# A change to a kernel

A Trainium2 kernel in raw Bass. Each change is traced through the code before it is run; then its result is given, and at the end why.

## The inputs

The reference program's inputs, by name, type and shape:

~~~text
x: float32 [8, 256, 512]
fside_S2_0: float32 [256]
ctx_2048: float32 [8, 256, 512]
L0_attn_w_qkv: float32 [1536, 512]
L0_attn_w_proj: float32 [512, 512]
L0_xattn_k: float32 [32, 512]
L0_ffn_gate: float32 [8, 512]
L0_ffn_expert_bias: float32 [8]
L0_ffn_w1: float32 [8, 256, 512]
L0_ffn_w2: float32 [8, 512, 256]
L0_ffn_w3: float32 [8, 256, 512]
L0_ffn_shared_w1: float32 [256, 512]
L0_ffn_shared_w2: float32 [512, 256]
L0_ffn_shared_w3: float32 [256, 512]
~~~

## The kernel

This version passes the check below. Parts that the changes do not touch are left out, as marked.

~~~python
from contextlib import ExitStack
import concourse.bass as bass
from concourse import mybir
from concourse.alu_op_type import AluOpType as ALU
F32 = mybir.dt.float32
F32R = mybir.dt.float32r
BF16 = mybir.dt.bfloat16
U32 = mybir.dt.uint32
I32 = mybir.dt.int32
ACT = mybir.ActivationFunctionType
AX = mybir.AxisListType
P = 128
B, N, D = 8, 256, 512
HEADS, DH = 16, 32
SCALE = float(DH) ** -0.5
MASKED = -9.0e15
FH, FI = 32, 8
E_N, HID = 8, 256
TOK = B * N
TILES = TOK // P
TB = N // P
C = D // P
HG, G = 4, 4
# ... lines 24 to 27 left out
CB = C * B
GT = 4
KB = 1024
GROUPS = TILES // GT
# ... lines 32 to 39 stand in the diff
class Steps:
    def __init__(self, engine, sem, per):
        self.engine, self.sem, self.per = engine, sem, per
    def begin(self, round_):
        self.base, self.k = round_ * self.per, 0
# ... lines 45 to 47 left out
    def wait(self, apart=None):
        self.engine.wait_ge(self.sem, self.base + self.k)
        if apart is not None:
            self.engine.sem_inc(apart, 1)
# ... lines 52 to 55 left out
        self.engine, self.sem, self.k = engine, sem, 0
# ... lines 57 to 88 left out
def decoder_layer(nc, x, skip, ctx_t, wqkv_t, wproj_t, kpad, gate_t, ebias, w13_t, w2_t, sw13_t, sw2_t, out):
    stack = ExitStack()
    with stack:
        base = -(-nc.sbuf_base // 128) * 128
        def at(name, kb, shape, dt):
            return nc.alloc_sbuf_tensor_at(name, shape, dt, offset=base + int(kb * KB))
        def sem(name):
            return stack.enter_context(nc.semaphore(name))
        ctxT = at("ctxT", 0, [P, C, TOK], F32)
        x1 = at("x1", 32, [P, TILES, D], F32)
        x1T = at("x1T", 64, [P, C, TOK], F32)
        convT = at("convT", 96, [P, C, TOK], F32)
# ... lines 101 to 125 left out
        identb = at("identb", 200.5, [P, P], BF16)
# ... lines 127 to 155 left out
        sw13h = at("sw13h", 64, [P, C, 2 * HID], F32R)
        sw13 = at("sw13", 72, [P, C, 2 * HID], F32)
        sw13l = at("sw13l", 72, [P, C, 2 * HID], F32R)
# ... lines 159 to 172 stand in the diff
        biased, top8, idxf, onehot = part(GT * E_N), part(GT * E_N), part(TOP * GT), part(TOP * GT * E_N)
# ... lines 174 to 181 stand in the diff
        exptab = at("exptab", 205.5, [P, 40], I32)
        earlier_ones = at("earlier_ones", 205.75, [P, P], BF16)
        onesb = at("onesb", 206, [P, P], BF16)
        iota8 = at("iota8", 206.25, [P, E_N], F32)
        iota_region = at("iota_region", 206.28125, [P, E_N], F32)
# ... lines 187 to 198 stand in the diff
        over, n_tiles, upto, n_upto = tab[:, 0:128], tab[:, 128:136], tab[:, 136:200], tab[:, 200:208]
        done8, done_n = tab[:, 208:208 + SLOTS * E_N], tab[:, 528:528 + SLOTS * E_N]
        expert, gone, within = tab[:, 848:848 + SLOTS], tab[:, 888:888 + SLOTS], tab[:, 928:928 + SLOTS]
# ... lines 202 to 208 stand in the diff
        def bank_bf(i):
            return ps[:, i, :].bitcast(BF16)
# ... lines 211 to 222 left out
            "qk_ready", "v_ready", "scores_ready", "negmax_ready", "probs_ready"))
        pT_ready, pv_done, rowsum_used, attnT_copied, aT_ready = (sem(n) for n in (
# ... lines 225 to 232 stand in the diff
        kv_ready, kvh_ready, kvl_dve, kvl_pool, conv_ready, prod_ready, red_ready, filtered = (sem(n) for n in (
            "kv_ready", "kvh_ready", "kvl_dve", "kvl_pool", "conv_ready", "prod_ready", "red_ready", "filtered"))
# ... lines 235 to 237 left out
        tables_made, table_step = sem("tables_made"), sem("table_step")
        cT_ready, cres_ready, cvar_ready, crstd_ready, cnmr_ready, x2_ready = (sem(n) for n in (
            "cT_ready", "cres_ready", "cvar_ready", "crstd_ready", "cnmr_ready", "x2_ready"))
        x2T_ready, x2T_copied, x2Th_copied, x2Tl_ready, sw13h_ready, sw13l_ready = (sem(n) for n in (
# ... lines 242 to 266 stand in the diff
            return bank_bf(s % 2)[:, 0:D]
        def up_bank(s):
            return bank(2 + s % 3)
        def down_bank(s):
            return bank(5 + s % 2)
        def sum_bank(pos):
            return bank(pos % 4 if pos < EARLY else 4 + (pos - EARLY + 3) % 4)
        WORK, OUT = (4, 5, 7), 6
        first_order = work_order({}, {**FRONT, 1: [("sum", 1)]})
        order, last_order = work_order(TAIL, FRONT), work_order(TAIL, {})
# ... lines 277 to 296 left out
        def filter_cols(buf, h):
            return buf[:, :, :].rearrange("p c (b t) -> p (c b) t", b=B)[:, :, ds(h * FI, FI)]
        def over_j(a):
# ... lines 300 to 305 stand in the diff
            xv = x.rearrange("(t p) d -> p t d", p=P)
            sp.dma_start(x1[:, 0:TB, :], xv[:, 0:TB, :]).then_inc(x_first, 16)
            for c in range(C):
                sp.dma_start(wstage[:, c, :], wqkv_t[c * P:(c + 1) * P, :]).then_inc(w_in[c], 16)
            sp.dma_start(kf[:, :], kpad[:, ZPAD - P + 1:ZPAD + D]).then_inc(k_in, 16)
            sp.dma_start(pstage[:, :, :], wproj_t.rearrange("(c p) o -> p c o", p=P)).then_inc(p_in, 16)
            sp.dma_start(x1[:, TB:TILES, :], xv[:, TB:TILES, :]).then_inc(x_rest, 16)
            sp.dma_start(ctxT[:, :, :], ctx_t.rearrange("(c p) t -> p c t", p=P)).then_inc(ctx_in, 16)
            sp.dma_start(skipb[:, :], bass.AP(skip.tensor, skip.offset, [[0, P], [1, FH * FI]])).then_inc(skip_in, 16)
            sp.wait_ge(kh_ready, 1)
            sp.dma_start(k_dram[:, 0, :], kfh[:, :].bitcast(F32)).then_inc(k_stored, 16)
            sp.wait_ge(kl_ready, 1)
            sp.dma_start(k_dram[:, 1, :], kfl[:, :].bitcast(F32)).then_inc(k_stored, 16)
            sp.wait_ge(k_stored, 32)
            row = D + P - 1
            sp.dma_start(toep_dram, bass.AP(k_dram.tensor, k_dram.offset + P - 1,
# ... lines 322 to 329 stand in the diff
            sp.dma_start(sw13[:, :, :], sw13_t.rearrange("(c p) o -> p c o", p=P)).then_inc(sw_in, 16)
            sp.dma_start(sw2[:, :, :], sw2_t.rearrange("(c p) o -> p c o", p=P)).then_inc(sw_in, 16)
# ... lines 332 to 359 stand in the diff
        def _(pool):
            nc.gpsimd.memset(ident[:, :], 0.0).then_inc(const_step, 1)
# ... lines 362 to 365 left out
            nc.gpsimd.affine_select(out=ident[:, :], in_=ident[:, :], compare_op=ALU.not_equal, fill=1.0,
                                    base=0, pattern=[[-1, P]], channel_multiplier=1).then_inc(const_step, 1)
            nc.gpsimd.affine_select(out=mask[:, :], in_=mask[:, :], compare_op=ALU.is_ge, fill=MASKED,
                                    base=0, pattern=[[-1, P]], channel_multiplier=1).then_inc(const_step, 1)
            pool.wait_ge(const_step, 6)
            nc.gpsimd.tensor_copy(identb[:, :], ident[:, :]).then_inc(consts_ready, 1)
# ... lines 372 to 375 left out
            def skip_term(j, w):
                for t in range(TB):
                    pool.wait_ge(w_free[w.side("x1T", t)], w.after("x1T", t))
                cols = ds(j * N, N)
# ... lines 380 to 431 left out
            def add_filter(h, s):
                if isinstance(h, int) and h == 0:
                    pool.wait_ge(skip_ready, B + 1)
                pool.wait_ge(red_ready, h + 1)
                pool.sem_inc(pool_waited, 1)
                nc.gpsimd.tensor_tensor(filter_cols(convT, h), filter_cols(convT, h), red[:, s, :, :],
                                        ALU.add).then_inc(conv_ready, 1)
# ... lines 439 to 465 left out
            nc.gpsimd.tensor_copy(onesb[:, :], ones[:, :]).then_inc(tables_made, 1)
            nc.gpsimd.memset(earlier_ones[:, :], 1.0).then_inc(table_step, 1)
            nc.gpsimd.memset(lower8[:, :, :], 1.0).then_inc(table_step, 1)
# ... lines 469 to 474 stand in the diff
            nc.gpsimd.affine_select(out=lower8[:, :, :], in_=lower8[:, :, :], compare_op=ALU.is_ge, fill=0.0,
                                    base=0, pattern=[[1, E_N], [-1, E_N]], channel_multiplier=0).then_inc(tables_made, 1)
# ... lines 477 to 483 stand in the diff
                nc.gpsimd.tensor_tensor(crstd[g % 2], cvare[g % 2], half.to_broadcast([P, GT]),
                                        ALU.pow).then_inc(crstd_ready, 1)
            def lower_x2T(g):
                pool.wait_ge(logits_ready, g + 1)
                pool.wait_ge(x2Th_copied, g * GT + GT)
                for c in range(C):
                    nc.gpsimd.tensor_tensor(x2Tl[g % 2][:, c, :], x2T[g % 2][:, c, :],
# ... lines 491 to 504 stand in the diff
            load_experts(w2, w2_t, 0, E_N, w2_in)
# ... lines 506 to 537 stand in the diff
                act.wait_ge(w_in[c], 16)
# ... lines 539 to 542 left out
            def round_weights(n):
                act.wait_ge(wrounded, n + 1)
                if n < 3:
                    cols = slice(n * D, (n + 1) * D)
                    nc.scalar.activation(wqkv[:, :, cols], wstage[:, :, cols], ACT.Copy,
                                         bias=-MAGIC).then_inc(wq_ready, 1)
                else:
                    nc.scalar.activation(wproj[:, :, :], pstage[:, :, :], ACT.Copy, bias=-MAGIC).then_inc(wq_ready, 1)
# ... lines 551 to 656 left out
            act.wait_ge(xn_ready, B + 1)
            nc.scalar.activation(x1[:, (B - 1) * TB:B * TB, :], xn[:, :, :], ACT.Copy).then_inc(x1_stored, 1)
# ... lines 659 to 662 left out
            for c in (0, 2):
                nc.scalar.activation(sw13h[:, c:c + 2, :], sw13[:, c:c + 2, :], ACT.Copy).then_inc(sw13h_ready, 1)
            def normalise2(g):
                act.wait_ge(cnmr_ready, g + 1)
                for i in range(GT):
                    row = x1[:, ORDER[g * GT + i], :]
                    nc.scalar.activation(row, row, ACT.Identity, bias=cnmr[g % 2][:, i:i + 1],
# ... lines 670 to 679 stand in the diff
            def gates(g):
# ... lines 681 to 715 stand in the diff
                    act.wait_ge(h_ready, s - 2)
                nc.scalar.activation(silu[:, s % 3, :], up_bank(s)[:, 0:HID], ACT.Silu).then_inc(silu_ready, 1)
# ... lines 718 to 724 stand in the diff
                    slot_silu(s)
# ... lines 726 to 736 left out
        def _(dve):
# ... lines 738 to 958 left out
            def reduce_filter(h, s, more):
                if not (isinstance(h, int) and h == 0):
                    dve.wait_ge(red_ready, h)
                dve.wait_ge(filtered, h + 1)
                nc.vector.tensor_tensor(
                    prod[:, :].rearrange("p (n j i) -> p n j i", n=CB, i=FI),
                    ps[:, s * C:(s + 1) * C, :].rearrange("p c (b j i) -> p (c b) j i", b=B, i=FI),
                    over_i(filter_cols(ctxT, h)), ALU.mult).then_inc(prod_ready, 1)
                dve.wait_ge(prod_ready, h + 1)
                if not (isinstance(h, int) and h < 2):
                    dve.wait_ge(conv_ready, h - 1)
                nc.vector.reduce_sum(red[:, s, :, :], prod[:, :].rearrange("p (n j i) -> p n j i", n=CB, i=FI),
                                     axis=AX.X).then_inc(red_ready, 1)
                if more:
                    low_parts(h + 2, s)
            def last_skip_term(t):
                n = B - 1 + t + 1
                cols, per = slice((B - 1) * N + t * P, (B - 1) * N + (t + 1) * P), P // FI
# ... lines 977 to 985 left out
                nc.vector.reduce_sum(sums, convT[:, :, cols].rearrange("p c (h i) -> p c h i", i=FI),
                                     axis=AX.X).then_inc(wskip_ready, 1)
                dve.wait_ge(wskip_ready, n)
                nc.vector.tensor_tensor(convT[:, :, cols].rearrange("p c (h i) -> p c h i", i=FI),
                                        ctxT[:, :, cols].rearrange("p c (h i) -> p c h i", i=FI),
                                        sums.unsqueeze(3).to_broadcast([P, C, per, FI]),
                                        ALU.mult).then_inc(skip_ready, 1)
# ... lines 993 to 996 left out
            dve.wait_ge(x1_stored, B)
            for h in range(2):
                reduce_filter(h, h, True)
# ... lines 1000 to 1015 stand in the diff
                fr.wait()
# ... lines 1017 to 1019 left out
                nc.vector.tensor_scalar(cvare[g % 2], cmv[g % 2].rearrange("p (t k) -> p t k", k=2)[:, :, 1], LN_EPS, None,
                                        ALU.add).then_inc(cvar_ready, 1)
            def shift2(g):
                dve.wait_ge(crstd_ready, g + 1)
                nc.vector.scalar_tensor_tensor(cnmr[g % 2], cmv[g % 2].rearrange("p (t k) -> p t k", k=2)[:, :, 0], -1.0,
                                               crstd[g % 2], ALU.mult, ALU.mult).then_inc(cnmr_ready, 1)
            def by_expert(a, n):
                return a.rearrange("p (n e) -> p n e", n=n)
            def choose(g):
                dve.wait_ge(gates_ready, g + 1)
# ... lines 1030 to 1032 left out
                for i in range(GT):
                    cols = slice(i * E_N, (i + 1) * E_N)
                    fr.done(nc.vector.max(top8[:, cols], biased[:, cols]))
                fr.wait()
                for i in range(GT):
                    cols = slice(i * E_N, (i + 1) * E_N)
# ... lines 1039 to 1052 left out
                with nc.allow_low_precision("counts up to 4, exact in bf16"):
                    nc.vector.reduce_sum(chosen_sum[:, g, :], chosen[:, g, :].rearrange("p (i e) -> p e i", i=GT),
                                         axis=AX.X).then_inc(chosen_ready, 1)
                nc.vector.reduce_sum(weight[:, g * TOP * GT:(g + 1) * TOP * GT], by_expert(picked, TOP * GT),
                                     axis=AX.X).then_inc(weight_ready, 1)
            def place(g):
                dve.wait_ge(weight_ready, g + 1)
                dve.wait_ge(rank_ready, g + 1)
                cols = slice(g * GT * E_N, (g + 1) * GT * E_N)
                fr.done(nc.vector.tensor_tensor(by_expert(slot8, GT), by_expert(bank(RANK)[:, cols], GT),
                                                iota_region[:, :].unsqueeze(1).to_broadcast([P, GT, E_N]), ALU.add))
                fr.wait()
                fr.done(nc.vector.tensor_tensor(picked.rearrange("p (k n) -> p k n", k=TOP),
                                                onehot.rearrange("p (k n) -> p k n", k=TOP),
                                                slot8.unsqueeze(1).to_broadcast([P, TOP, GT * E_N]), ALU.mult))
                fr.wait()
                fr.done(nc.vector.reduce_sum(slotf, by_expert(picked, TOP * GT), axis=AX.X))
# ... lines 1070 to 1078 stand in the diff
                fr.done(nc.vector.tensor_tensor(by_expert(over, E_N), counts.unsqueeze(2).to_broadcast([P, E_N, REGION]),
                                                iota_tile[:, :].unsqueeze(1).to_broadcast([P, E_N, REGION]), ALU.is_gt))
                fr.wait()
                fr.done(nc.vector.reduce_sum(n_tiles, by_expert(over, E_N), axis=AX.X))
# ... lines 1083 to 1095 left out
                nc.vector.tensor_scalar(exptab[:, 0:SLOTS], expert, E_N - 1.0, None, ALU.min).then_inc(schedule_ready, 1)
# ... lines 1097 to 1100 left out
                nc.vector.scalar_tensor_tensor(rowtab[:, 0:SLOTS], expert, float(REGION), within, ALU.mult,
                                               ALU.add).then_inc(schedule_ready, 1)
# ... lines 1103 to 1128 stand in the diff
                    dve.wait_ge(up_ready, s - 1)
                nc.vector.tensor_copy(xsT[:, s % 2, :, :], xsT_bank(s).rearrange("p (c n) -> p c n",
                                                                                c=C)).then_inc(xsT_copied, 1)
            def hidden(s):
                dve.wait_ge(silu_ready, s + 1)
                if s >= 3:
# ... lines 1135 to 1144 stand in the diff
                if pos >= 4:
                    dve.wait_ge(out_ready, pos - 3)
                nc.vector.tensor_tensor(y2[:, pos % 4, :], sum_bank(pos), x1[:, ORDER[pos], :],
                                        ALU.add).then_inc(y2_ready, 1)
# ... lines 1149 to 1153 left out
                nc.vector.tensor_scalar(yvare[pos % 4], ymv[pos % 4][:, 1:2], LN_EPS, None, ALU.add).then_inc(yvar_ready, 1)
            def shift3(pos):
                dve.wait_ge(yrstd_ready, pos + 1)
                nc.vector.scalar_tensor_tensor(ynmr[pos % 4], ymv[pos % 4][:, 0:1], -1.0, yrstd[pos % 4], ALU.mult,
                                               ALU.mult).then_inc(ynmr_ready, 1)
# ... lines 1159 to 1164 left out
        def _(pe):
# ... lines 1166 to 1366 left out
            with pe.Fori(1, FH // 4) as r:
# ... lines 1368 to 1388 stand in the diff
                if g > 0:
                    pe.wait_ge(gates_ready, g)
                for i in range(GT):
                    pe.wait_ge(x2T_copied, g * GT + i + 1)
                    for c in range(C):
                        col = (g * GT + i) * E_N
                        last = nc.tensor.matmul(bank(LOGITS)[:, col:col + E_N], x2T[g % 2][:, c, i * P:(i + 1) * P],
# ... lines 1396 to 1417 stand in the diff
            def rank(g):
                pe.wait_ge(chosen_ready, g + 1)
                n = GT * E_N
                out = bank(RANK)[:, g * n:(g + 1) * n]
                nc.tensor.matmul(out, earlier_ones[:, :], chosen[:, g, :], start=True, stop=False)
                for j in range(GT - 1):
                    last = nc.tensor.matmul(out[:, (j + 1) * E_N:].rearrange("p (i e) -> p i e", e=E_N), onesb[:, :],
                                     chosen[:, g, j * E_N:(j + 1) * E_N].unsqueeze(1).to_broadcast(
                                         [P, GT - 1 - j, E_N]), start=False, stop=g == 0 and j == GT - 2)
                for j in range(g):
                    last = nc.tensor.matmul(out.rearrange("p (i e) -> p i e", e=E_N), onesb[:, :],
                                     chosen_sum[:, j, :].unsqueeze(1).to_broadcast([P, GT, E_N]), start=False,
                                     stop=j == g - 1)
                if g == GROUPS - 1:
                    for j in range(GROUPS):
# ... lines 1433 to 1487 stand in the diff
                for hc in range(2 * HID // P):
                    for c in range(C):
                        last = nc.tensor.matmul(up_bank(s)[:, hc * P:(hc + 1) * P],
# ... lines 1491 to 1493 left out
            def down(s):
                pe.wait_ge(h_ready, s + 1)
                if s >= 2:
                    pe.wait_ge(y_ready, s - 1)
# ... lines 1498 to 1510 left out
            def shared_down(pos):
                if pos == EARLY + 2:
                    pe.wait_ge(y_ready, SLOTS)
                if pos >= EARLY + 4:
                    pe.wait_ge(y2_ready, pos - 3)
                for hc in range(2):
# ... lines 1517 to 1527 stand in the diff
            for pos in range(EARLY, EARLY + AHEAD):
                shared_down(pos)
            for pos in range(TILES):
# ... lines 1531 to 1565 left out
~~~

## The check

Each version is built for the chip and then run in the instruction-level simulator with its race detector on. The run must end, and the outputs must be finite and agree with the reference within bounds. A version can fail by a data race, a semaphore race, a deadlock, NaN or inf, wrong values, a read of memory that it has not written, or a refusal by the build. The simulator fills memory that was never written with NaN and refuses most reads of bytes that still belong to an earlier tile.

## Change 1, to the kernel above

~~~diff
--- before.py
+++ after.py
@@ -32,8 +32,10 @@
 TOP = 2
 REGION = TOK // P
 SLOTS = TOP * TILES + E_N - 1
-REGIONS = E_N * REGION + E_N - 1
-ZPAD = D // 2
+REGIONS = E_N * REGION + E_N
+ROW = D // 2 + 1
+ZPAD = ROW
+RING = 12
 ORDER = [b * TB + half for half in range(TB) for b in range(B)]
 def ds(i, n):
     return bass.ds(i, n)
@@ -159,14 +161,15 @@
         sw2 = at("sw2", 80, [P, HID // P, D], F32)
         gate = at("gate", 84, [P, C, E_N], F32)
         biasb = at("biasb", 84.125, [P, E_N], F32)
-        csmall = at("csmall", 84.25, [P, 672], F32)
-        xrow = at("xrow", 87, [P, GT * TOP, D], BF16)
+        csmall = at("csmall", 84.25, [P, 500], F32)
+        xrow_a = at("xrow_a", 86.625, [P, 9, 2 * ROW], BF16)
+        xrow_b = at("xrow_b", 196, [P, RING - 9, 2 * ROW], BF16)
         hsT = at("hsT", 176, [P, 2, TOK], F32)
-        sig = at("sig", 192, [P, 2, 2, GT * P], F32)
+        sig = at("sig", 192, [P, 2, GT * P], F32)
         used = [0]
         def part(n):
             used[0] += n
-            assert used[0] <= 672
+            assert used[0] <= 500
             return csmall[:, used[0] - n:used[0]]
         cstats, cmv, cvare, crstd, cnmr = ([part(n) for a in range(2)] for n in (6 * GT, 2 * GT, GT, GT, GT))
         scores = [part(GT * E_N) for a in range(2)]
@@ -174,8 +177,8 @@
         picked, slot8, slotf = part(TOP * GT * E_N), part(GT * E_N), part(TOP * GT)
         weight = part(GROUPS * TOP * GT)
         ystats, ymv, yvare, yrstd, ynmr = ([part(n) for a in range(4)] for n in (6, 2, 1, 1, 1))
-        chosen = at("chosen", 86.875 - 0.3125, [P, GROUPS, GT * E_N], BF16)
-        chosen_sum = at("chosen_sum", 86.8125, [P, GROUPS, E_N], BF16)
+        chosen = at("chosen", 86.25, [P, GROUPS, GT * E_N], BF16)
+        chosen_sum = at("chosen_sum", 86.5, [P, GROUPS, E_N], BF16)
         idx8 = at("idx8", 205, [P, GT * E_N], U32)
         slots = at("slots", 205.125, [P, GROUPS * TOP * GT], U32)
         rowtab = at("rowtab", 205.25, [P, 40], I32)
@@ -187,12 +190,15 @@
         iota_tile = at("iota_tile", 206.3125, [P, REGION], F32)
         iota_slot = at("iota_slot", 206.375, [P, SLOTS], F32)
         lower8 = at("lower8", 206.5625, [P, E_N, E_N], F32)
-        slot_x = at("slot_x", 96, [P, 4, D], BF16)
-        xsT = at("xsT", 100, [P, 2, C, P], BF16)
-        silu = at("silu", 102, [P, 3, HID], F32)
-        hT = at("hT", 105, [P, 3, 2, P], BF16)
-        slot_y = at("slot_y", 107, [P, 4, D], BF16)
-        yg = at("yg", 112, [P, 4, TOP, D], BF16)
+        slot_x = at("slot_x", 96, [P, 8, 2 * ROW], BF16)
+        xsT = at("xsT", 105, [P, 2, C, P], BF16)
+        silu = at("silu", 107, [P, 3, HID], F32)
+        hT = at("hT", 110, [P, 3, 2, P], BF16)
+        slot_y = at("slot_y", 112, [P, 4, D], BF16)
+        yg = at("yg", 96, [P, 8, TOP, D], BF16)
+        dest = at("dest", 202.8125, [P, GROUPS * GT * TOP], F32)
+        spare_row = at("spare_row", 202.9375, [P, 1], F32)
+        spare, y_row = at("spare", 86.5625, [P, 8], F32), at("y_row", 86.59375, [P, 8], U32)
         y2 = at("y2", 0, [P, 4, D], F32)
         orow = at("orow", 120, [P, 4, D], F32)
         tab = at("tab", 120, [P, 1024], F32)
@@ -202,7 +208,8 @@
         k_dram = nc.dram_tensor("k_dram", (FH, 2, P - 1 + D), F32, kind="Internal").ap()
         toep_dram = nc.dram_tensor("toep_dram", (2 * FH, P, D), F32, kind="Internal").ap()
         diag_dram = nc.dram_tensor("diag_dram", (FH, P, P), F32, kind="Internal").ap()
-        slot_dram = nc.dram_tensor("slot_dram", (REGIONS, P, D // 2), F32, kind="Internal").ap()
+        slot_dram = nc.dram_tensor("slot_dram", (REGIONS, P, ROW), F32, kind="Internal").ap()
+        y_dram = nc.dram_tensor("y_dram", (1 + TOP * TOK + P, D // 2), F32, kind="Internal").ap()
         ps = stack.enter_context(nc.psum_tensor("ps", [P, 8, 512], F32))
         def bank(i):
             return ps[:, i, :]
@@ -225,8 +232,8 @@
             "pT_ready", "pv_done", "rowsum_used", "attnT_copied", "aT_ready"))
         ostep, oq_ready, oqT_ready, proj_ready = (sem(n) for n in (
             "ostep", "oq_ready", "oqT_ready", "proj_ready"))
-        resid_ready, lstep, var_ready, rstd_ready, xn_ready, x1T_ready, x1_stored = (sem(n) for n in (
-            "resid_ready", "lstep", "var_ready", "rstd_ready", "xn_ready", "x1T_ready", "x1_stored"))
+        lstep, var_ready, rstd_ready, xn_ready, x1T_ready, x1_stored = (sem(n) for n in (
+            "lstep", "var_ready", "rstd_ready", "xn_ready", "x1T_ready", "x1_stored"))
         diag_made = sem("diag_made")
         toep_in = [sem("toep_in0"), sem("toep_in1")]
         k_in, kh_ready, kl_ready, k_stored = (sem(n) for n in ("k_in", "kh_ready", "kl_ready", "k_stored"))
@@ -242,25 +249,33 @@
             "x2T_ready", "x2T_copied", "x2Th_copied", "x2Tl_ready", "sw13h_ready", "sw13l_ready"))
         logits_ready, gates_ready, chosen_ready, weight_ready, rank_ready, slots_ready = (sem(n) for n in (
             "logits_ready", "gates_ready", "chosen_ready", "weight_ready", "rank_ready", "slots_ready"))
-        sh_a_ready, sh_silu, sh_b_ready, hs_ready = (sem(n) for n in ("sh_a_ready", "sh_silu", "sh_b_ready", "hs_ready"))
-        rows_ready, scattered, xs_zeroed, schedule_ready = (sem(n) for n in (
-            "rows_ready", "scattered", "xs_zeroed", "schedule_ready"))
-        xs_in = [sem("xs_in%d" % a) for a in range(4)]
+        sh_a_ready, sh_sig, sh_silu, sh_b_ready, hs_ready = (sem(n) for n in (
+            "sh_a_ready", "sh_sig", "sh_silu", "sh_b_ready", "hs_ready"))
+        rows_ready, dest_ready, xs_zeroed, schedule_ready, y_row_step, y_row_ready = (sem(n) for n in (
+            "rows_ready", "dest_ready", "xs_zeroed", "schedule_ready", "y_row_step", "y_row_ready"))
+        scattered = [sem("scattered%d" % a) for a in range(RING // TOP)]
+        rows_in = [sem("rows_in%d" % a) for a in range(8)]
         xsT_ready, xsT_copied, up_ready, silu_ready, h_ready, down_ready, y_ready = (sem(n) for n in (
             "xsT_ready", "xsT_copied", "up_ready", "silu_ready", "h_ready", "down_ready", "y_ready"))
-        ys_stored = [sem("ys_stored%d" % a) for a in range(4)]
-        yg_in = [sem("yg_in%d" % a) for a in range(4)]
+        ys_placed = [sem("ys_placed%d" % a) for a in range(4)]
         sum_ready, y2_ready, yvar_ready, yrstd_ready, ynmr_ready, out_ready = (sem(n) for n in (
             "sum_ready", "y2_ready", "yvar_ready", "yrstd_ready", "ynmr_ready", "out_ready"))
         stored = [sem("stored%d" % a) for a in range(4)]
         early_ready, early_added = sem("early_ready"), sem("early_added")
         front_step, dve_waited, pool_waited = sem("front_step"), sem("dve_waited"), sem("pool_waited")
         W13_EARLY = 4
-        def conv_bank(pos):
-            return bank(pos % 2)
-        def x2T_bank(pos):
-            return bank(2 + pos % 2)
-        SHARED_A, SHARED_B, LOGITS, RANK = 4, 5, 6, 7
+        def front_use(pos, second):
+            return pos // GT * 2 * GT + (GT if second else 0) + pos % GT
+        def front_bank(pos, second):
+            return bank(front_use(pos, second) % 3)
+        def shared_bank(g, hc, w):
+            return bank(3 + (4 * g + 2 * hc + w) % 3)
+        def xrow(n):
+            n %= RING
+            return xrow_a[:, n, :] if n < 9 else xrow_b[:, n - 9, :]
+        def early_bank(pos):
+            return bank((0, 1, 2, LOGITS)[pos % 4])
+        LOGITS, RANK = 6, 7
         EARLY = 6
         COUNTS = GROUPS * GT * E_N
         def xsT_bank(s):
@@ -300,6 +315,12 @@
             return a.unsqueeze(3).to_broadcast([P, a.shape[1], FI, FI])
         def over_i(a):
             return a.unsqueeze(2).to_broadcast([P, a.shape[1], FI, FI])
+        def loaded(engine, table, most):
+            values = []
+            for at_ in range(0, SLOTS, 13):
+                values += nc.values_load_multi_w_load_instructions(table[:, at_:at_ + 13], engines=[engine], min_val=0,
+                                                                   max_val=most)[1]
+            return values
         block = stack.enter_context(nc.Block())
         @block.sync
         def _(sp):
@@ -322,8 +343,9 @@
                                             [[row, 2 * FH], [-1, P], [1, D]])).then_inc(toep_made, 16)
             sp.dma_start(diag_dram, bass.AP(kpad.tensor, kpad.offset + ZPAD,
                                             [[D + ZPAD, FH], [-1, P], [1, P]])).then_inc(diag_made, 16)
-            sp.dma_start(slot_dram.rearrange("r p d -> (r p) d"),
-                         bass.AP(kpad.tensor, kpad.offset, [[0, REGIONS * P], [1, ZPAD]])).then_inc(xs_zeroed, 16)
+            sp.dma_start(slot_dram.rearrange("r p d -> (r p) d").rearrange("(a h) d -> a h d", h=FH),
+                         bass.AP(kpad.tensor, kpad.offset, [[0, REGIONS * P // FH], [D + ZPAD, FH],
+                                                            [1, ROW]])).then_inc(xs_zeroed, 16)
             sp.wait_ge(toep_made, 16)
             sp.wait_ge(diag_made, 16)
             sp.wait_ge(kv_ready, 2 * FH)
@@ -332,28 +354,32 @@
             sp.dma_start(gate[:, :, :], gate_t.rearrange("(c p) e -> p c e", p=P)).then_inc(gate_in, 16)
             sp.dma_start(biasb[:, :], bass.AP(ebias.tensor, ebias.offset, [[0, P], [1, E_N]])).then_inc(gate_in, 16)
             sp.wait_ge(schedule_ready, 2)
-            sp.wait_ge(scattered, 16 * TOP * TILES)
-            rows = []
-            def load_slots(s):
-                rows.append(nc.sync.value_load(rowtab[0:1, s:s + 1], min_val=0, max_val=REGIONS - 1))
-                if s >= 4:
-                    sp.wait_ge(xsT_ready, s - 3)
-                sp.dma_start(slot_x[:, s % 4, :].bitcast(F32),
-                             slot_dram[ds(rows[s], 1)].rearrange("r p d -> p (r d)")).then_inc(xs_in[s % 4], 16)
-            def store_slots(s):
-                sp.wait_ge(y_ready, s + 1)
-                sp.dma_start(slot_dram[ds(rows[s], 1)].rearrange("r p d -> p (r d)"),
-                             slot_y[:, s % 4, :].bitcast(F32)).then_inc(ys_stored[s % 4], 16)
+            for a in range(RING // TOP):
+                sp.wait_ge(scattered[a], 16 * TOP * len(range(a, TILES, RING // TOP)))
+            rows = loaded(mybir.EngineType.SP, rowtab[0:1, 0:SLOTS], REGIONS - 1)
             for s in range(SLOTS):
-                load_slots(s)
-                if s >= 4:
-                    store_slots(s - 4)
-            for s in range(SLOTS - 4, SLOTS):
-                store_slots(s)
+                if s >= 8:
+                    sp.wait_ge(xsT_ready, s - 7)
+                    sp.wait_ge(y_row_ready, s - 7)
+                sp.dma_start(slot_x[:, s % 8, :].bitcast(F32),
+                             slot_dram[ds(rows[s], 1)].rearrange("r p d -> p (r d)")).then_inc(rows_in[s % 8], 16)
+            def load_routed(pos):
+                t = ORDER[pos]
+                if pos >= 8:
+                    sp.wait_ge(sum_ready, pos - 7)
+                sp.dma_start(yg[:, pos % 8, :, :].rearrange("p k d -> p (k d)").bitcast(F32),
+                             y_dram[1 + TOP * t * P:1 + TOP * (t + 1) * P, :].rearrange(
+                                 "(p k) d -> p (k d)", k=TOP)).then_inc(rows_in[pos % 8], 16)
+            for a in range(4):
+                sp.wait_ge(ys_placed[a], 16 * len(range(a, SLOTS, 4)))
+            for pos in range(8):
+                load_routed(pos)
             ov = out.rearrange("(t p) d -> p t d", p=P)
             for pos in range(TILES):
                 sp.wait_ge(out_ready, pos + 1)
                 sp.dma_start(ov[:, ORDER[pos], :], orow[:, pos % 4, :]).then_inc(stored[pos % 4], 16)
+                if pos + 8 < TILES:
+                    load_routed(pos + 8)
             for a in range(4):
                 sp.wait_ge(stored[a], 16 * (TILES // 4))
         @block.gpsimd
@@ -469,6 +495,10 @@
             for table, step in ((iota8, 1), (iota_region, REGION * P), (iota_tile, P), (iota_slot, 1)):
                 nc.gpsimd.iota(table[:, :], pattern=[[step, table.shape[1]]], base=0, channel_multiplier=0,
                                allow_small_or_imprecise_dtypes=True).then_inc(tables_made, 1)
+            nc.gpsimd.iota(dest[:, :], pattern=[[TOP * P, TB], [TOP * N, B], [1, TOP]], base=1, channel_multiplier=TOP,
+                           allow_small_or_imprecise_dtypes=True).then_inc(tables_made, 1)
+            nc.gpsimd.iota(spare_row[:, :], pattern=[[0, 1]], base=1 + TOP * TOK, channel_multiplier=1,
+                           allow_small_or_imprecise_dtypes=True).then_inc(tables_made, 1)
             pool.wait_ge(table_step, 2)
             nc.gpsimd.affine_select(out=earlier_ones[:, :], in_=earlier_ones[:, :], compare_op=ALU.is_ge, fill=0.0,
                                     base=-1, pattern=[[1, P]], channel_multiplier=-1).then_inc(tables_made, 1)
@@ -477,7 +507,6 @@
             for h in range(FH - 3, FH - 1):
                 add_filter(h, h % 2)
             lower_sw13(0)
-            add_filter(FH - 1, 1)
             lower_sw13(2)
             def root2(g):
                 pool.wait_ge(cvar_ready, g + 1)
@@ -491,14 +520,16 @@
                                             x2Th[g % 2][:, c, :].bitcast(F32), ALU.subtract).then_inc(x2Tl_ready, 1)
             def scatter(g, i):
                 for k in range(TOP):
+                    n = (g * GT + i) * TOP + k
                     pool.wait_ge(slots_ready, g + 1)
-                    pool.wait_ge(rows_ready, (g * GT + i) * TOP + k + 1)
+                    pool.wait_ge(rows_ready, n + 1)
                     col = (g * TOP + k) * GT + i
                     nc.gpsimd.indirect_dma_start(
                         slot_dram.rearrange("r p d -> (r p) d"),
                         bass.IndirectOffsetOnAxis(ap=slots[:, col:col + 1], axis=0),
-                        xrow[:, i * TOP + k, :].bitcast(F32), None).then_inc(scattered, 16)
+                        xrow(n).bitcast(F32), None).then_inc(scattered[n // TOP % (RING // TOP)], 16)
             root2(0)
+            add_filter(FH - 1, 1)
             pool.wait_ge(filtered, FH)
             pool.wait_ge(prod_ready, FH)
             load_experts(w13, w13_t, W13_EARLY, E_N, w13_in)
@@ -506,32 +537,29 @@
             pool.wait_ge(xs_zeroed, 16)
             for g in range(GROUPS):
                 lower_x2T(g)
-                scatter(g, 0)
-                scatter(g, 1)
+                if g > 0:
+                    scatter(g - 1, 0)
+                    scatter(g - 1, 1)
                 if g + 1 < GROUPS:
                     root2(g + 1)
-                scatter(g, 2)
-                scatter(g, 3)
-            def gather(pos):
-                g, i = pos // GT, pos % GT
-                if pos >= 4:
-                    pool.wait_ge(sum_ready, pos - 3)
-                for k in range(TOP):
-                    col = (g * TOP + k) * GT + i
-                    nc.gpsimd.indirect_dma_start(
-                        yg[:, pos % 4, k, :].bitcast(F32), None, slot_dram.rearrange("r p d -> (r p) d"),
-                        bass.IndirectOffsetOnAxis(ap=slots[:, col:col + 1], axis=0)).then_inc(yg_in[pos % 4], 16)
+                if g > 0:
+                    scatter(g - 1, 2)
+                    scatter(g - 1, 3)
+            for i in range(GT):
+                scatter(GROUPS - 1, i)
+            def place_slots(s):
+                pool.wait_ge(y_row_ready, s + 1)
+                pool.wait_ge(y_ready, s + 1)
+                nc.gpsimd.indirect_dma_start(
+                    y_dram, bass.IndirectOffsetOnAxis(ap=y_row[:, s % 8:s % 8 + 1], axis=0),
+                    slot_y[:, s % 4, :].bitcast(F32), None).then_inc(ys_placed[s % 4], 16)
+            for s in range(SLOTS):
+                place_slots(s)
             def root3(pos):
                 pool.wait_ge(yvar_ready, pos + 1)
                 nc.gpsimd.tensor_tensor(yrstd[pos % 4], yvare[pos % 4], half, ALU.pow).then_inc(yrstd_ready, 1)
-            for a in range(4):
-                pool.wait_ge(ys_stored[a], 16 * len(range(a, SLOTS, 4)))
-            for pos in range(4):
-                gather(pos)
             for pos in range(TILES):
                 root3(pos)
-                if pos + 4 < TILES:
-                    gather(pos + 4)
         @block.scalar
         def _(act):
             for c in range(C):
@@ -670,10 +698,12 @@
                                          scale=crstd[g % 2][:, i:i + 1]).then_inc(x2_ready, 1)
             def x2T_copy(g, i):
                 pos = g * GT + i
+                if pos == 0:
+                    act.wait_ge(prod_ready, FH)
                 if g >= 2 and i == 0:
                     act.wait_ge(sh_b_ready, 2 * (g - 1))
                 act.wait_ge(x2T_ready, pos + 1)
-                src = x2T_bank(pos).rearrange("p (c n) -> p c n", c=C)
+                src = front_bank(pos, True).rearrange("p (c n) -> p c n", c=C)
                 cols = slice(i * P, (i + 1) * P)
                 nc.scalar.activation(x2T[g % 2][:, :, cols], src, ACT.Copy).then_inc(x2T_copied, 1)
                 nc.scalar.activation(x2Th[g % 2][:, :, cols], src, ACT.Copy).then_inc(x2Th_copied, 1)
@@ -681,35 +711,41 @@
                 act.wait_ge(logits_ready, g + 1)
                 cols = slice(g * GT * E_N, (g + 1) * GT * E_N)
                 nc.scalar.activation(scores[g % 2], bank(LOGITS)[:, cols], ACT.Sigmoid).then_inc(gates_ready, 1)
-            def shared_silu(g, hc):
+            def shared_sigmoid(g, hc):
                 act.wait_ge(sh_a_ready, g * 2 + hc + 1)
-                if g >= 2:
-                    act.wait_ge(hs_ready, (g - 2) * 2 + hc + 1)
-                nc.scalar.activation(sig[:, g % 2, hc, :], bank(SHARED_A), ACT.Silu).then_inc(sh_silu, 1)
+                if g == 0 and hc == 0:
+                    act.wait_ge(red_ready, FH)
+                if g >= 1:
+                    act.wait_ge(hs_ready, (g - 1) * 2 + hc + 1)
+                nc.scalar.activation(sig[:, hc, :], shared_bank(g, hc, 0), ACT.Sigmoid).then_inc(sh_sig, 1)
             def rows(g):
                 act.wait_ge(weight_ready, g + 1)
-                if g > 0:
-                    act.wait_ge(scattered, 16 * g * GT * TOP)
                 for i in range(GT):
                     for k in range(TOP):
+                        n = (g * GT + i) * TOP + k
+                        if n >= RING:
+                            act.wait_ge(scattered[n // TOP % (RING // TOP)], 16 * TOP * (n // RING))
                         col = (g * TOP + k) * GT + i
-                        nc.scalar.activation(xrow[:, i * TOP + k, :], x1[:, ORDER[g * GT + i], :], ACT.Copy,
+                        nc.scalar.activation(xrow(n)[:, D:].bitcast(F32), dest[:, n:n + 1], ACT.Copy).then_inc(dest_ready, 1)
+                        nc.scalar.activation(xrow(n)[:, 0:D], x1[:, ORDER[g * GT + i], :], ACT.Copy,
                                              scale=weight[:, col:col + 1]).then_inc(rows_ready, 1)
             normalise2(0)
             for i in range(GT):
                 x2T_copy(0, i)
             for g in range(GROUPS):
                 gates(g)
-                shared_silu(g, 0)
-                rows(g)
+                shared_sigmoid(g, 0)
                 if g + 1 < GROUPS:
                     normalise2(g + 1)
                     x2T_copy(g + 1, 0)
                     x2T_copy(g + 1, 1)
-                shared_silu(g, 1)
+                else:
+                    rows(g)
+                shared_sigmoid(g, 1)
                 if g + 1 < GROUPS:
                     x2T_copy(g + 1, 2)
                     x2T_copy(g + 1, 3)
+                    rows(g)
             def slot_silu(s):
                 act.wait_ge(up_ready, s + 1)
                 if s >= 3:
@@ -718,7 +754,7 @@
             def y_copy(s):
                 act.wait_ge(down_ready, s + 1)
                 if s >= 4:
-                    act.wait_ge(ys_stored[s % 4], 16 * (s // 4))
+                    act.wait_ge(ys_placed[s % 4], 16 * (s // 4))
                 nc.scalar.activation(slot_y[:, s % 4, :], down_bank(s), ACT.Copy).then_inc(y_ready, 1)
             for s in range(SLOTS + 2):
                 if s < SLOTS:
@@ -1000,16 +1036,15 @@
             with dve.Fori(1, FH // 2 - 1) as r:
                 for s in range(2):
                     reduce_filter(r * 2 + s, s, True)
-            for h in (FH - 2, FH - 1):
-                reduce_filter(h, h % 2, False)
+            reduce_filter(FH - 2, (FH - 2) % 2, False)
             dve.wait_ge(gate_in, 32)
-            dve.wait_ge(tables_made, 7)
+            dve.wait_ge(tables_made, 9)
             fr = Count(dve, front_step)
             def residual2(g, i):
                 pos = g * GT + i
                 row = x1[:, ORDER[pos], :]
                 dve.wait_ge(cT_ready, pos + 1)
-                nc.vector.tensor_tensor(row, conv_bank(pos), row, ALU.add).then_inc(cres_ready, 1)
+                nc.vector.tensor_tensor(row, front_bank(pos, False), row, ALU.add).then_inc(cres_ready, 1)
                 dve.wait_ge(cres_ready, pos + 1)
                 fr.done(nc.vector.bn_stats(cstats[g % 2][:, 6 * i:6 * i + 6], row))
             def moments2(g):
@@ -1070,9 +1105,12 @@
                 fr.wait()
                 nc.vector.tensor_copy(slots[:, g * TOP * GT:(g + 1) * TOP * GT], slotf).then_inc(slots_ready, 1)
             def shared_hidden(g, hc):
-                dve.wait_ge(sh_b_ready, g * 2 + hc + 1)
-                dve.wait_ge(sh_silu, g * 2 + hc + 1)
-                nc.vector.tensor_tensor(hsT[:, hc, g * GT * P:(g + 1) * GT * P], sig[:, g % 2, hc, :], bank(SHARED_B),
+                n = g * 2 + hc + 1
+                dve.wait_ge(sh_sig, n)
+                nc.vector.tensor_tensor(sig[:, hc, :], sig[:, hc, :], shared_bank(g, hc, 0), ALU.mult).then_inc(sh_silu, 1)
+                dve.wait_ge(sh_silu, n)
+                dve.wait_ge(sh_b_ready, n)
+                nc.vector.tensor_tensor(hsT[:, hc, g * GT * P:(g + 1) * GT * P], sig[:, hc, :], shared_bank(g, hc, 1),
                                         ALU.mult).then_inc(hs_ready, 1)
             def schedule():
                 counts = bank(RANK)[:, COUNTS:COUNTS + E_N]
@@ -1103,26 +1141,30 @@
             for i in range(GT):
                 residual2(0, i)
             moments2(0)
+            reduce_filter(FH - 1, (FH - 1) % 2, False)
             shift2(0)
             for g in range(GROUPS):
-                choose(g)
                 if g + 1 < GROUPS:
                     residual2(g + 1, 0)
                     residual2(g + 1, 1)
-                shared_hidden(g, 0)
-                place(g)
-                if g + 1 < GROUPS:
+                    shared_hidden(g, 0)
                     residual2(g + 1, 2)
                     residual2(g + 1, 3)
                     moments2(g + 1)
+                    choose(g)
                     shift2(g + 1)
+                    shared_hidden(g, 1)
+                    place(g)
                 else:
+                    choose(g)
+                    shared_hidden(g, 0)
+                    place(g)
                     schedule()
-                shared_hidden(g, 1)
+                    shared_hidden(g, 1)
             for pos in range(EARLY):
                 dve.wait_ge(early_ready, pos + 1)
                 row = x1[:, ORDER[pos], :]
-                nc.vector.tensor_tensor(row, bank(pos % 4), row, ALU.add).then_inc(early_added, 1)
+                nc.vector.tensor_tensor(row, early_bank(pos), row, ALU.add).then_inc(early_added, 1)
             def xsT_copy(s):
                 dve.wait_ge(xsT_ready, s + 1)
                 if s >= 2:
@@ -1135,10 +1177,20 @@
                     dve.wait_ge(down_ready, s - 2)
                 nc.vector.tensor_tensor(hT[:, s % 3, :, :].rearrange("p c n -> p (c n)"), silu[:, s % 3, :],
                                         up_bank(s)[:, HID:2 * HID], ALU.mult).then_inc(h_ready, 1)
+            def y_rows(s):
+                mark = slot_x[:, s % 8, D:].bitcast(F32)
+                if s >= 8:
+                    dve.wait_ge(ys_placed[s % 4], 16 * (s // 4 - 1))
+                nc.vector.tensor_scalar(spare[:, s % 8:s % 8 + 1], mark, 0.0, spare_row[:, :], ALU.is_equal,
+                                        ALU.mult).then_inc(y_row_step, 1)
+                dve.wait_ge(y_row_step, s + 1)
+                nc.vector.tensor_tensor(y_row[:, s % 8:s % 8 + 1], spare[:, s % 8:s % 8 + 1], mark,
+                                        ALU.add).then_inc(y_row_ready, 1)
             xsT_copy(0)
             for s in range(SLOTS):
                 if s + 1 < SLOTS:
                     xsT_copy(s + 1)
+                y_rows(s)
                 hidden(s)
             def residual3(pos):
                 dve.wait_ge(sum_ready, pos + 1)
@@ -1368,21 +1420,24 @@
                 filters(r, False)
             pe.wait_ge(gate_in, 32)
             pe.wait_ge(sw_in, 32)
-            pe.wait_ge(tables_made, 7)
+            pe.wait_ge(tables_made, 9)
+            def front_free(pos, second):
+                use = front_use(pos, second) - 3
+                if use >= 0:
+                    was = use // (2 * GT) * GT + use % GT
+                    pe.wait_ge(x2Th_copied if use % (2 * GT) >= GT else cres_ready, was + 1)
             def transpose_conv(pos):
-                if pos >= 2:
-                    pe.wait_ge(cres_ready, pos - 1)
+                front_free(pos, False)
                 for c in range(C):
                     t = ORDER[pos]
-                    last = nc.tensor.transpose(conv_bank(pos)[:, c * P:(c + 1) * P], convT[:, c, t * P:(t + 1) * P],
+                    last = nc.tensor.transpose(front_bank(pos, False)[:, c * P:(c + 1) * P], convT[:, c, t * P:(t + 1) * P],
                                                ident[:, :])
                 last.then_inc(cT_ready, 1)
             def transpose_x2(pos):
                 pe.wait_ge(x2_ready, pos + 1)
-                if pos >= 2:
-                    pe.wait_ge(x2Th_copied, pos - 1)
+                front_free(pos, True)
                 for c in range(C):
-                    last = nc.tensor.transpose(x2T_bank(pos)[:, c * P:(c + 1) * P],
+                    last = nc.tensor.transpose(front_bank(pos, True)[:, c * P:(c + 1) * P],
                                                x1[:, ORDER[pos], c * P:(c + 1) * P], ident[:, :])
                 last.then_inc(x2T_ready, 1)
             def gate_logits(g):
@@ -1396,22 +1451,22 @@
                                                 gate[:, c, :], start=c == 0, stop=c == C - 1)
                 last.then_inc(logits_ready, 1)
             def shared_up(g, hc, terms):
-                for w, out_bank, ready in ((0, SHARED_A, sh_a_ready), (1, SHARED_B, sh_b_ready)):
+                for w, ready in ((0, sh_a_ready), (1, sh_b_ready)):
                     cols = slice(w * HID + hc * P, w * HID + (hc + 1) * P)
                     for n in terms:
                         if n == 0 and w == 0:
                             pe.wait_ge(x2Th_copied, g * GT + GT)
-                            if g > 0 or hc > 0:
-                                pe.wait_ge(sh_silu, g * 2 + hc)
-                        if n == 0 and w == 1 and (g > 0 or hc > 0):
-                            pe.wait_ge(hs_ready, g * 2 + hc)
+                        if n == 0:
+                            use = 4 * g + 2 * hc + w - 3
+                            if use >= 0:
+                                pe.wait_ge(hs_ready if use % 2 else sh_silu, use // 2 + 1)
                         if n == 1 and g == 0 and hc == 0 and w == 0:
                             pe.wait_ge(sw13l_ready, 2)
                         weights, moving = ((sw13h, x2Th), (sw13l, x2Th), (sw13h, x2Tl))[n]
                         for c in range(C):
                             if n == 2 and w == 0 and hc == 0:
                                 pe.wait_ge(x2Tl_ready, g * C + c + 1)
-                            last = nc.tensor.matmul(bank(out_bank), weights[:, c, cols], moving[g % 2][:, c, :],
+                            last = nc.tensor.matmul(shared_bank(g, hc, w), weights[:, c, cols], moving[g % 2][:, c, :],
                                                     start=n == 0 and c == 0, stop=n == 2 and c == C - 1)
                     if 2 in terms:
                         last.then_inc(ready, 1)
@@ -1433,55 +1488,61 @@
                         last = nc.tensor.matmul(bank(RANK)[:, COUNTS:COUNTS + E_N], onesb[:, :], chosen_sum[:, j, :],
                                                 start=j == 0, stop=j == GROUPS - 1)
                 last.then_inc(rank_ready, 1)
-            pe.wait_ge(conv_ready, FH)
+            pe.wait_ge(prod_ready, FH - 1)
+            pe.wait_ge(conv_ready, FH // 2)
             for i in range(GT):
                 transpose_conv(i)
             for i in range(GT):
                 transpose_x2(i)
+            pe.wait_ge(prod_ready, FH)
             gate_logits(0)
             pe.wait_ge(sw13h_ready, 2)
             for g in range(GROUPS):
                 more = g + 1 < GROUPS
                 shared_up(g, 0, (0, 1))
                 if more:
+                    if g == 1:
+                        pe.wait_ge(conv_ready, FH)
                     transpose_conv((g + 1) * GT)
                     transpose_conv((g + 1) * GT + 1)
                 shared_up(g, 0, (2,))
                 if more:
                     transpose_conv((g + 1) * GT + 2)
                     transpose_conv((g + 1) * GT + 3)
-                rank(g)
-                shared_up(g, 1, (0, 1))
-                if more:
+                    shared_up(g, 1, (0, 1))
                     transpose_x2((g + 1) * GT)
                     transpose_x2((g + 1) * GT + 1)
-                shared_up(g, 1, (2,))
-                if more:
+                    shared_up(g, 1, (2,))
                     transpose_x2((g + 1) * GT + 2)
                     transpose_x2((g + 1) * GT + 3)
+                    rank(g)
                     gate_logits(g + 1)
+                else:
+                    rank(g)
+                    shared_up(g, 1, (0, 1))
+                    shared_up(g, 1, (2,))
+            pe.wait_ge(gates_ready, GROUPS)
             for pos in range(EARLY):
                 if pos >= 4:
                     pe.wait_ge(early_added, pos - 3)
                 for hc in range(2):
-                    last = nc.tensor.matmul(bank(pos % 4), hsT[:, hc, pos * P:(pos + 1) * P], sw2[:, hc, :],
+                    last = nc.tensor.matmul(early_bank(pos), hsT[:, hc, pos * P:(pos + 1) * P], sw2[:, hc, :],
                                             start=hc == 0, stop=hc == 1)
                 last.then_inc(early_ready, 1)
             pe.wait_ge(w13_in, 32)
             pe.wait_ge(w2_in, 16)
             pe.wait_ge(schedule_ready, 2)
             pe.wait_ge(early_added, EARLY)
-            experts = []
+            experts = loaded(mybir.EngineType.PE, exptab[0:1, 0:SLOTS], E_N - 1)
             def transpose_slots(s):
-                pe.wait_ge(xs_in[s % 4], 16 * (s // 4 + 1))
+                pe.wait_ge(rows_in[s % 8], 16 * (s // 8 + 1))
                 if s >= 2:
                     pe.wait_ge(xsT_copied, s - 1)
                 for c in range(C):
-                    last = nc.tensor.transpose(xsT_bank(s)[:, c * P:(c + 1) * P], slot_x[:, s % 4, c * P:(c + 1) * P],
+                    last = nc.tensor.transpose(xsT_bank(s)[:, c * P:(c + 1) * P], slot_x[:, s % 8, c * P:(c + 1) * P],
                                                identb[:, :])
                 last.then_inc(xsT_ready, 1)
             def up(s):
-                experts.append(nc.tensor.value_load(exptab[0:1, s:s + 1], min_val=0, max_val=E_N - 1))
                 pe.wait_ge(xsT_copied, s + 1)
                 if s >= 3:
                     pe.wait_ge(h_ready, s - 2)
@@ -1517,11 +1578,11 @@
                     nc.tensor.matmul(sum_bank(pos), hsT[:, hc, pos * P:(pos + 1) * P], sw2[:, hc, :],
                                      start=hc == 0, stop=False)
             def add_routed(pos):
-                pe.wait_ge(yg_in[pos % 4], 16 * TOP * (pos // 4 + 1))
+                pe.wait_ge(rows_in[pos % 8], 16 * (len(range(pos % 8, SLOTS, 8)) + pos // 8 + 1))
                 if 4 <= pos < EARLY:
                     pe.wait_ge(y2_ready, pos - 3)
                 for k in range(TOP):
-                    last = nc.tensor.matmul(sum_bank(pos), identb[:, :], yg[:, pos % 4, k, :],
+                    last = nc.tensor.matmul(sum_bank(pos), identb[:, :], yg[:, pos % 8, k, :],
                                             start=pos < EARLY and k == 0, stop=k == TOP - 1)
                 last.then_inc(sum_ready, 1)
             AHEAD = 4
~~~

### Trace

1. Hunks in order.
- Constants: `REGIONS` 135 to 136, `ROW`=257, `ZPAD`=257, `RING`=12.
- SBUF: `csmall` shrinks; `xrow_a/b`, `sig`, `chosen`, `slot_x` and `yg` are recut; `dest`, `spare_row`, `spare` and `y_row` are new.
- DRAM: wider `slot_dram`, new `y_dram`.
- Semaphores: `scattered` x6, `rows_in` x8, `ys_placed` x4, `sh_sig`, `dest_ready`, `y_row_*`.
- PSUM: `front_bank` 0-2, `shared_bank` 3-5, `early_bank`.
- SP: zero fill, bulk register loads, slot loads, plain loads of `yg`.
- Pool: two iotas, a later last `add_filter`, scatters one group late, `place_slots`.
- ACT: sigmoid, marked rows. DVE: last filter moved, group order changed, `y_rows`. PE: new waits and order.

2. Space. The parts sum to 88+64+136+104+32+44=468, under 500. `csmall` ends at 86272+2000=88272 B; `chosen` starts at 88320 and ends at 88576; `chosen_sum` ends at 88640, `spare` at 88672, `y_row` at 88704, which is where `xrow_a` starts. It takes 9*1028=9252 and ends at 97956, below 98304 (96 KiB). `slot_x` ends at 106528, below `xsT` at 107520. `sig` ends at 196 KiB, where `xrow_b` starts; that ends near 199.01, below `identb`. The neighbours of `dest` at 202.8125 are in left-out lines.

3. Zero fill. 136*128/32=544, so source and destination are both 544 x 32 x 257. The source reads the first 257 elements of each `kpad` row, the pad if the host uses `ZPAD`; that code is left out. At 544/16=34 outer entries per engine there are 1088 runs, far below 65,535. Idle slots use rows up to 128+6, inside 136.

4. Marks. `dest` is 1+256*half+512*b+k+2p. With `ORDER[pos]=b*2+half`, the token row is 256b+128half+p, so this is 1+2*token+k, from 1 to 4096. Spare rows are 4097 to 4224; `y_dram` has 4225 rows. Mark 0 means an unfilled row. `load_routed` reads rows 1+2tP onward with (p k) order, which matches. `tables_made` goes from 7 to 9, and both waits say 9; ACT reads `dest` after `weight_ready`, which DVE raises after that wait.

5. Does `scatter` see the mark, as nobody waits on `dest_ready`? ACT writes the mark first, the row second with `rows_ready`. The Trainium skill's PSUM page calls ScalarE's queue strict FIFO, and one [P,1] write precedes a 512-wide one on that pipe. The unchanged `lower_x2T` likewise waits only on `x2Th_copied` while reading `x2T` from the activation before. The write is ordered through the engine.

6. The ring. n=12 is position 6 and waits `scattered[0]`>=32, both scatters of position 0. n=31, position 15, waits `scattered[3]`>=64, for positions 3 and 9. SP waits 96 for a=0..3 and 64 for a=4,5, matching 3 and 2 positions. `rows(1)` needs positions 0 and 1, scattered in Pool trip 1 before `root2(2)`; `rows(3)` needs up to position 9, scattered in trip 3 by `scatter(2,1)`. No cycle.

7. Front banks. Uses run 0-3 (conv), 4-7 (x2), 8-11 and so on in PE order. Use 3 waits `cres_ready` 1; use 7 waits `x2Th_copied` 1; use 8 (conv 4) waits `x2Th_copied` 2; use 11 waits `cres_ready` 5. Each names the reader three uses back. The last filter has s=1, banks 4-7, so fronts 0-2 need only `prod_ready` 31, which is waited; `prod_ready` 32 precedes banks 3-7. Positions 0-7 are half 0, filters 0-15, covered by `conv_ready` 16; position 8 follows the wait for 32 at g=1.

8. Shared banks. Use 3 (0,1,w1) waits `sh_silu` 1; use 4 waits `hs_ready` 1; use 5 `sh_silu` 2; use 15 `sh_silu` 7. These are the last readers. `early_bank` uses 0-2 after `x2Th_copied` 16 and bank 6 after `gates_ready` 4. Single-buffered `sig` waits `hs_ready` (g-1)*2+hc+1.

9. Deadlock in the new order? DVE does residual(0), moments(0), filter 31, then `shift2(0)`. Pool reaches `root2(0)` needing only `cvar_ready`, then the last add. In group 0, DVE residual 4,5 gets conv 4,5 from PE, `shared_hidden(0,0)` frees use 0, residual 6,7, `choose`, and `shift2(1)` needs `root2(1)`, which Pool reaches after `lower_x2T(0)`. ACT `normalise2(1)` then feeds PE, then `sh_a_ready` 2, `sh_sig` 2, `rank(0)`, `place(0)`. Group 3 has `rank` before `shared_up(3,1)` and `place` before `shared_hidden(3,1)`. It advances.

10. Does the early `sig` write hit `red`, still read by Pool's last add? `sh_a_ready` needs `x2Tl_ready`, which Pool issues after that add. Closed wherever `red` lies.

11. Slot loop. Slot s>=8 waits `xsT_ready` and `y_row_ready` s-7, so both readers of the old row are done. `y_rows(s)` follows `xsT_copy(s)`, hence `rows_in`. Its operands are one [P,1] stream, an immediate and one fp32 pointer, all from partition 0; the second op waits on `y_row_step`. `y_row[s%8]` reuse waits 16*(s//4-1), exactly through s-8; s-4 cannot have been issued before that, as its `y_copy` waits for s-8.

12. `rows_in` counts: residues 0-6 have five slots, 7 has four; `add_routed` adds pos//8+1 to that. `yg` covers `slot_x` to `hT`, but loads start after every `ys_placed`, so after every mark, hidden and down. Positions from 8 wait `sum_ready` pos-7. `y_dram` is read only after all placements, and every row 1-4096 has a writer.

13. `loaded` takes 39 entries as 13+13+13, after `schedule_ready` on both engines. The registers were also all kept in lists before. Its builder is not printed.

14. Is every `y_dram` write unique? Inside one placement, yes: spare rows differ by partition. Across placements, no: two idle slots both write 4097-4224, and `place_slots(s)` orders only against placements up to s-4 through `y_copy`. Used tiles number 32 to 39, so two idle slots are likely. The Trainium skill's DMA page says two DMAs on one engine are not ordered, so these writes overlap unordered. They carry the MLP of zero rows, equal zeros, and no load touches those rows: values cannot suffer. It fails only if the detector resolves indirect rows and does not order one Pool queue's writes, which the printed lines do not settle.

15. Weighing. Counts, ring, banks and order close. The riskiest access is the shared spare rows in `y_dram`; values close because `load_routed` stops at row 4096, but a data race report stays possible. The forecast is a pass, narrowly, with B the main alternative.

Verdict before the run: it passes the check (chance of passing: 60 in 100).

### Result

The version failed with a data race.

~~~text
RaceCondition: Single-core race (core 0)
WRITE(y_dram) without proper synchronization with prior op WRITE(y_dram) that updates ys_placed1 to 64, but this WRITE only waited on ys_placed1 >= 48. Both are SDMA packets (numbered per (queue, engine) ring, over the whole run, in the order their producers registered them): prior is packet #80 on SWDGE queue 0 (qPoolDynamic) engine 8; current is packet #82 on SWDGE queue 0 (qPoolDynamic) engine 8: same ring (engine 8), but no packet from #80 up to (not including) #82 carries DMB or WB, and a bit on the later packet itself orders nothing before it. Remedy: DMB or WB on the earlier packet (or  [cut]
Prior Instruction I-1488 :  PL DMACopy out=[dt.float32@y_dram_set:[[256, 4225], [1, 256]]] in=[dt.float32@slot_y_125_set+256:[[1024, 128], [1, 256]], dt.uint32@y_row_130_set+5:[[8, 128], [1, 1]], R[Pool_last_index_1486]] queue=qPoolDynamic mode=Copy oob_is_err=True cce_op=AluOpType.bypass single_packet=False ant_dge_precooked=False  update:S[ys_placed1]+=16
Current Instruction I-1498 :  PL DMACopy out=[dt.float32@y_dram_set:[[256, 4225], [1, 256]]] in=[dt.float32@slot_y_125_set+768:[[1024, 128], [1, 256]], dt.uint32@y_row_130_set+7:[[8, 128], [1, 1]], R[Pool_last_index_1496]] queue=qPoolDynamic mode=Copy oob_is_err=True cce_op=AluOpType.bypass single_packet=False ant_dge_precooked=False  update:S[ys_placed3]+=16
~~~

## Trying a fix

Step 14 found this. The prior write, `ys_placed1` to 64 with `y_row` column 5, is slot 13; the current one, column 7 and `ys_placed3`, is slot 15. Its wait reaches slot 9 (48). Unfilled rows of partly filled tiles share those spare rows too. Four spare blocks match the existing order against s-4.

~~~diff
--- before.py
+++ after.py
@@ -198,5 +198,5 @@
         yg = at("yg", 96, [P, 8, TOP, D], BF16)
         dest = at("dest", 202.8125, [P, GROUPS * GT * TOP], F32)
-        spare_row = at("spare_row", 202.9375, [P, 1], F32)
+        spare_row = at("spare_row", 206.53125, [P, 4], F32)
         spare, y_row = at("spare", 86.5625, [P, 8], F32), at("y_row", 86.59375, [P, 8], U32)
         y2 = at("y2", 0, [P, 4, D], F32)
@@ -210,5 +210,5 @@
         diag_dram = nc.dram_tensor("diag_dram", (FH, P, P), F32, kind="Internal").ap()
         slot_dram = nc.dram_tensor("slot_dram", (REGIONS, P, ROW), F32, kind="Internal").ap()
-        y_dram = nc.dram_tensor("y_dram", (1 + TOP * TOK + P, D // 2), F32, kind="Internal").ap()
+        y_dram = nc.dram_tensor("y_dram", (1 + TOP * TOK + 4 * P, D // 2), F32, kind="Internal").ap()
         ps = stack.enter_context(nc.psum_tensor("ps", [P, 8, 512], F32))
         def bank(i):
@@ -498,5 +498,5 @@
             nc.gpsimd.iota(dest[:, :], pattern=[[TOP * P, TB], [TOP * N, B], [1, TOP]], base=1, channel_multiplier=TOP,
                            allow_small_or_imprecise_dtypes=True).then_inc(tables_made, 1)
-            nc.gpsimd.iota(spare_row[:, :], pattern=[[0, 1]], base=1 + TOP * TOK, channel_multiplier=1,
+            nc.gpsimd.iota(spare_row[:, :], pattern=[[P, 4]], base=1 + TOP * TOK, channel_multiplier=1,
                            allow_small_or_imprecise_dtypes=True).then_inc(tables_made, 1)
             pool.wait_ge(table_step, 2)
@@ -1182,5 +1182,5 @@
                 if s >= 8:
                     dve.wait_ge(ys_placed[s % 4], 16 * (s // 4 - 1))
-                nc.vector.tensor_scalar(spare[:, s % 8:s % 8 + 1], mark, 0.0, spare_row[:, :], ALU.is_equal,
+                nc.vector.tensor_scalar(spare[:, s % 8:s % 8 + 1], mark, 0.0, spare_row[:, s % 4:s % 4 + 1], ALU.is_equal,
                                         ALU.mult).then_inc(y_row_step, 1)
                 dve.wait_ge(y_row_step, s + 1)
~~~

Rows 4097 to 4608 form four blocks. Slot s shares one only with s-4, which `y_copy(s)` has waited for before `place_slots(s)`. The 16-byte table at 206.53125 fits between `iota_slot`, ending at 211484 B, and `lower8` at 211520. Its largest value, 4608, is exact in fp32 and inside 4609 rows. No count changes. The remaining risk is a later fault hidden so far, or an earlier tile from a left-out line in that gap. Chance of passing: 85 in 100.

The patched version passed the check.

The pass confirms that separate spare rows remove the conflict, and that the move of `spare_row` goes with it; the version was not run on a chip. It is a cure that adds no wait and gives up no overlap. "Slot s shares one only with s-4" is false: every slot with the same s % 4 shares the block, and the chain of placements through `y_copy` orders them all.

## Why change 1 failed

The deciding rule: two DMA writes to the same bytes need a completion wait, even on one ring, as the Trainium skill's DMA page says. Before the change `store_slots(s)` wrote each slot's tile to its own region, `rows[s]`, so no two stores met.

On a chip the unordered writes are real but harmless by the code: `load_routed` stops at row 4096, so no value in a spare row is ever read (not run).

The trace in hindsight. Step 14 found the shared rows and the missing order, then let them go. Its "two idle slots are likely" is too narrow: step 4 had set "Mark 0 means an unfilled row", and any expert whose count is not a multiple of 128 leaves such rows. With at most three earlier placements in flight, neighbouring partial tiles can collide long before the idle ones.

"Values cannot suffer" holds, but the check fails a race whatever the values. "It fails only if the detector resolves indirect rows" is false: a detector that took the whole of `y_dram` as the target of each write would find more conflicts, not fewer. How the detector treats one Pool queue was not printed before the run (the message now shows that sharing a ring does not order these two writes), but the DMA page cited in that same step says one engine gives no order. Step 15 should have forecast a data race.

Step 5's parallel is false: `lower_x2T` also waits on `logits_ready`, and `gate_logits` waits on `x2T_copied` for all four tiles of the group, so that read is ordered by semaphores. The patched version leaves `scatter` without a wait on `dest_ready` and passed, which settles nothing for the chip.

To carry over. When an indirect DMA scatter sends unused rows to a dummy row, list every slot that can produce one, partial tiles included, and give each DMA in flight its own dummy rows or a wait on the earlier completion semaphore, even if nobody reads them.
